# A change to a kernel

A Trainium2 kernel in Tile. Each change is traced through the code before it is run; then its result is given, and at the end why.

## The inputs

From the reference program:

~~~python
kernel_name = 'mk_adj_resnorm_d4_adj_512_0ef04c'
~~~

The reference program's inputs, by name, type and shape:

~~~text
x: float32 [128, 64, 512]
adj: float32 [128, 64, 64]
nodemask: bool [128, 64]
L0_gnn_W1: float32 [1024, 512]
L0_gnn_b1: float32 [1024]
L0_gnn_gamma: float32 [1024]
L0_gnn_beta: float32 [1024]
L0_gnn_W2: float32 [512, 1024]
L0_gnn_b2: float32 [512]
L1_gnn_w: float32 [512, 512]
L1_gnn_a: float32 [512]
L2_gnn_W1: float32 [512, 512]
L2_gnn_b1: float32 [512]
L2_gnn_W2: float32 [512, 512]
L2_gnn_b2: float32 [512]
L2_gnn_W3: float32 [512, 512]
L2_gnn_b3: float32 [512]
L3_gnn_W_qkv: float32 [512, 1536]
L3_gnn_W_out: float32 [512, 512]
L3_gnn_b_out: float32 [512]
~~~

## The kernel

This version passes the check below. Parts that the changes do not touch are left out, as marked.

~~~python
from contextlib import ExitStack, nullcontext
import concourse.bass as bass
import concourse.tile as tile
from concourse import mybir
from concourse.masks import make_identity
from concourse._compat import with_exitstack
FP = mybir.dt.float32
U8 = mybir.dt.uint8
AF = mybir.ActivationFunctionType
ALU = mybir.AluOpType
AX = mybir.AxisListType
P = 128
C = 64
D = 512
DH = 1024
HEADS = 8
G = 4
T = G * P
KD = D // P
Q = 256
EPS = 1e-5
BIG = 3.4028234663852886e38
LA = LD = LG = 0.33
B11, B21, B22, T1, T2, T3, T4 = range(7)
ORDER = (B11, T1, T2, B21, T3, B22, T4)
RING = 20
# ... lines 27 to 55 left out
):
    nc = tc.nc
    NT = x.shape[0]
    NPAIR = NT // P
    NGRP = NPAIR // G
    SCALE = 64 ** -0.5
    const = ctx.enter_context(tc.tile_pool(name="const", bufs=1))
    wring = ctx.enter_context(tc.tile_pool(name="wring", bufs=RING))
    xp = ctx.enter_context(tc.tile_pool(name="xp", bufs=3))
    big = ctx.enter_context(tc.tile_pool(name="big", bufs=8))
    sp = ctx.enter_context(tc.tile_pool(name="sp", bufs=3))
    work = ctx.enter_context(tc.tile_pool(name="work", bufs=7))
    grp = ctx.enter_context(tc.tile_pool(name="grp", bufs=2))
    small = ctx.enter_context(tc.tile_pool(name="small", bufs=4))
    dram = ctx.enter_context(tc.tile_pool(name="dram", bufs=1, space=bass.MemoryType.DRAM))
    ps_acc = ctx.enter_context(tc.tile_pool(name="ps_acc", bufs=4, space=bass.MemoryType.PSUM))
    ps_gt = ctx.enter_context(tc.tile_pool(name="ps_gt", bufs=4, space=bass.MemoryType.PSUM))
    ident = const.tile([P, P], FP, name="ident")
    make_identity(nc, ident)
    identc = const.tile([P, C], FP, name="identc")
    nc.vector.tensor_add(identc, ident[:, 0:C], ident[:, C:P])
    bones = const.tile([P, 2, C], FP, name="bones")
# ... lines 78 to 80 left out
    ones = const.tile([P, P], FP, name="ones")
    nc.vector.memset(ones, 1.0)
    eps_t = const.tile([P, 1], FP, name="eps_t")
    nc.vector.memset(eps_t, EPS)
    def load_group(q):
        g0 = q * 2 * G
        atc = grp.tile([P, G, C], FP, name=f"atc_{q}", tag="atc", bufs=3)
        nc.sync.dma_start(out=atc, in_=adjT[g0 : g0 + 2 * G].rearrange("(p g) e i -> (g e) p i", g=2))
        adn = grp.tile([P, G, C], FP, name=f"adn_{q}", tag="adn", bufs=2)
        nc.sync.dma_start(out=adn, in_=adj[g0 : g0 + 2 * G].rearrange("(p g) i e -> (g i) p e", g=2))
        wb = grp.tile([P, G, C], FP, name=f"wb_{q}", tag="wb", bufs=1)
        for h in range(2):
            nc.sync.dma_start(
                out=wb[h * C : (h + 1) * C],
                in_=adj[g0 : g0 + 2 * G, 0, :].rearrange("(p g) e -> g p e", g=2)[h].partition_broadcast(C),
            )
        xg = xp.tile([P, G, D], FP, name=f"x_{q}", tag="x")
        nc.sync.dma_start(
            out=xg, in_=x[q * T : (q + 1) * T, :].rearrange("(p t) d -> t p d", t=P)
        )
        atx = grp.tile([P, 2, C], FP, name=f"atx_{q}", tag="atx", bufs=3)
        for h in range(2):
            nc.sync.dma_start(
                out=atx[h * C : (h + 1) * C],
                in_=adjT[g0 : g0 + 2 * G].rearrange("(a z) e i -> z e a i", z=4)[1 + h],
            )
        return dict(q=q, atc=atc, atx=atx, adn=adn, wb=wb, x=xg)
    first = load_group(0)
    def load_row(src, n, name):
        t = const.tile([P, n], FP, name=name)
        nc.gpsimd.dma_start(out=t, in_=src.partition_broadcast(P))
        return t
    def load_col(src, n, name):
        t = const.tile([P, n], FP, name=name)
        nc.gpsimd.dma_start(out=t, in_=src.rearrange("(c p) -> p c", p=P))
        return t
    b1_bc = load_row(b1, DH, "b1_bc")
    ga_col = load_col(gamma, DH // P, "ga_col")
    be_col = load_col(beta, DH // P, "be_col")
# ... lines 120 to 124 left out
    wa_bc = const.tile([P, D], FP, name="wa_bc")
    bw_bc = const.tile([P, D], FP, name="bw_bc")
    mcol8 = const.tile([P, NPAIR], U8, name="mcol8")
    nc.gpsimd.dma_start(out=mcol8, in_=mask_col)
    mcol = const.tile([P, NPAIR], FP, name="mcol")
    nc.vector.tensor_copy(mcol, mcol8)
    mi8 = const.tile([P, NPAIR], U8, name="mi8")
    nc.gpsimd.dma_start(out=mi8, in_=mask_i)
    mi = const.tile([P, NPAIR], FP, name="mi")
    nc.vector.tensor_copy(mi, mi8)
    class Weight:
        def __init__(self, src, col0, name, halves=1, scaled=False):
            self.src, self.col0, self.name, self.halves, self.scaled = src, col0, name, halves, scaled
            self.kept = []
        def quad_src(self, u, k, n):
            r0, c0 = (u * 2 + k) * 2 * P, self.col0 + n * Q
            return self.src[r0 : r0 + 2 * P, c0 : c0 + Q].rearrange("(c p) n -> p c n", p=P)
        def tile(self, what, q, u):
            return wring.tile([P, 2, Q], FP, name=f"{self.name}{what}_{q}_{u}", tag="wq")
        def load(self, q, what, u):
            t = self.tile(f"w{what}", q, u)
            if what < 3 and not self.scaled:
                k, n = ((0, 0), (1, 0), (1, 1))[what]
                nc.sync.dma_start(out=t, in_=self.quad_src(u, k, n))
            else:
                nc.sync.dma_start(out=t, in_=self.kept[u][what])
            return t
        def load_quads(self):
            quads = []
            for u in range(self.halves):
                b = {}
                for k, n in ((0, 0), (0, 1), (1, 1), (1, 0)):
                    b[k, n] = self.tile(f"b{k}{n}", 0, u)
                    nc.sync.dma_start(out=b[k, n], in_=self.quad_src(u, k, n))
                quads.append(b)
            return quads
        def make(self, quads):
            got = [[None] * self.halves for _ in range(7)]
            if self.scaled:
                beta_times(quads)
            for u, b in enumerate(quads):
                if self.scaled:
                    for (k, n), t in b.items():
                        c0 = (u * 2 + k) * 2
                        g2 = ga_col[:, c0 : c0 + 2].unsqueeze(2).to_broadcast([P, 2, Q])
                        nc.vector.tensor_mul(t, t, g2)
                t1, t2, t3, t4 = (self.tile(f"t{n}", 0, u) for n in range(1, 5))
                nc.vector.tensor_sub(t1, b[0, 1], b[0, 0])
                nc.vector.tensor_sub(t2, b[1, 1], t1)
                nc.vector.tensor_sub(t3, b[1, 1], b[0, 1])
                nc.vector.tensor_sub(t4, b[1, 0], t2)
                made = {T1: t1, T2: t2, T3: t3, T4: t4}
                whole = {B11: b[0, 0], B21: b[1, 0], B22: b[1, 1]}
                kept = {}
                for what, t in (whole | made if self.scaled else made).items():
                    kept[what] = dram.tile([P, 2, Q], FP, name=f"{self.name}k{what}_{u}", tag=f"{self.name}k{what}_{u}")
                    nc.sync.dma_start(out=kept[what], in_=t)
                self.kept.append(kept)
                for what, t in (whole | made).items():
                    got[what][u] = t
            return got
    def beta_times(quads):
        bb = sp.tile([P, DH // P, P], FP, name="bb", tag="s")
        nc.vector.tensor_copy(bb, be_col.unsqueeze(2).to_broadcast([P, DH // P, P]))
        ps = ps_gt.tile([P, 2, Q], FP, name="bwps", tag="gt")
        for n in range(2):
            for c in range(DH // P):
                u, k, kc = c // 4, c // 2 % 2, c % 2
                nc.tensor.matmul(
                    ps[:, n, :], bb[:, c, :], quads[u][k, n][:, kc, :],
                    start=(c == 0 and n == 0), stop=(c == DH // P - 1), skip_group_check=True,
                )
        nc.scalar.copy(bw_bc, ps.rearrange("p n f -> p (n f)"))
    w_1 = [Weight(W1T, n * D, f"w1{'ab'[n]}") for n in range(2)]
    w_2 = Weight(W2T, 0, "w2", halves=2, scaled=True)
    w_g = [Weight(t, 0, f"gw{'abc'[n]}") for n, t in enumerate((gW1, gW2, gW3))]
    w_q, w_k, w_v = (Weight(Wqkv, n * D, f"w{'qkv'[n]}") for n in range(3))
    w_o = Weight(Wout, 0, "wo")
    class Stream:
        def __init__(self, uses):
            self.todo = []
            for wt, q in uses:
                if wt is None:
                    self.todo.append((wt, q, None, KD))
                elif q == 0:
                    self.todo.append((wt, q, None, 8 * wt.halves))
                else:
                    self.todo += [(wt, q, what, wt.halves) for what in ORDER]
            self.here = {}
            self.held = 0
        def pump(self):
            while self.todo and self.held + self.todo[0][3] <= RING:
                wt, q, what, n = self.todo.pop(0)
                if wt is None:
                    got = []
                    for c in range(KD):
                        t = wring.tile([P, D], FP, name=f"ww_{q}_{c}", tag="wq")
                        nc.sync.dma_start(out=t, in_=w[c * P : (c + 1) * P, :])
                        got.append(t)
                elif q == 0:
                    got = wt.load_quads()
                else:
                    got = [wt.load(q, what, u) for u in range(wt.halves)]
                self.here[wt, q, what] = got
                self.held += n
        def take(self, wt, q, what=None):
            self.pump()
            if wt is None:
                return self.here.pop((wt, q, None))
            if q > 0:
                return self.here.pop((wt, q, what))
            if (wt, q, None) in self.here:
                self.here[wt, q] = wt.make(self.here.pop((wt, q, None)))
            return self.here[wt, q][what]
        def done(self, wt, q, what=None):
            if wt is None:
                self.held -= KD
            elif q > 0:
                self.held -= wt.halves
            elif what == ORDER[-1]:
                self.held -= 8 * wt.halves
            self.pump()
    def make_wa():
        a_bc = work.tile([P, D], FP, name="a_bc", tag="w")
        nc.gpsimd.dma_start(out=a_bc, in_=a.partition_broadcast(P))
        wa_col = small.tile([P, KD], FP, name="wa_col", tag="wa_col", bufs=1)
        for c in range(KD):
            wr = work.tile([P, D], FP, name=f"wr_{c}", tag="w")
            nc.sync.dma_start(out=wr, in_=w[c * P : (c + 1) * P, :])
            prod = work.tile([P, D], FP, name=f"waprod_{c}", tag="w")
            nc.vector.tensor_mul(prod, wr, a_bc)
            nc.vector.reduce_sum(wa_col[:, c : c + 1], prod, axis=AX.X)
        dg = work.tile([P, KD, P], FP, name="wa_diag", tag="w")
        for c in range(KD):
            nc.vector.tensor_scalar_mul(dg[:, c, :], ident, wa_col[:, c : c + 1])
        ps = ps_gt.tile([P, D], FP, name="wa_ps", tag="gt")
        nc.tensor.matmul(ps, ones, dg.rearrange("p c d -> p (c d)"), start=True, stop=True)
        nc.scalar.copy(wa_bc, ps)
    def bcast(t, n):
        return t.unsqueeze(2).to_broadcast([P, n, C])
    def row2(t, c0):
        return t[:, c0 : c0 + Q].unsqueeze(1).to_broadcast([P, 2, Q])
    def rstd(mv, n, key):
        rs = small.tile([P, n], FP, name=f"rs_{key}", tag="rs")
        nc.scalar.activation(rs, mv[:, :, 1], AF.Sqrt, bias=eps_t)
        nc.vector.reciprocal(rs, rs)
        return rs
    def layer_norm(xg, key):
        mv = small.tile([P, G, 2], FP, name=f"mv_{key}", tag="mv")
        for p in range(G):
            st = small.tile([P, 6], FP, name=f"st_{key}_{p}", tag="st")
            nc.vector.bn_stats(st, xg[:, p, :])
            nc.vector.bn_aggr(mv[:, p, :], st)
        rs = rstd(mv, G, key)
        for p in range(G):
            nc.vector.tensor_scalar(
                xg[:, p, :], xg[:, p, :], mv[:, p, 0:1], rs[:, p : p + 1], ALU.subtract, ALU.mult
            )
    def graph_T(src, mat, dst, duo, key):
        ps = [ps_gt.tile([P, 4, 2, C], FP, name=f"gt_{key}_{duo}_{g}", tag="gt") for g in range(2)]
        for c in range(4):
            for p in range(2):
                for f in range(2):
                    for g in range(2):
                        rows, c0 = slice(g * C, (g + 1) * C), c * P + f * C
                        nc.tensor.matmul(
                            ps[g][f * C : (f + 1) * C, c, p, :],
                            src(2 * duo + p)[rows, c0 : c0 + C],
                            mat[rows, 2 * duo + p, :],
                            start=True, stop=True,
                        )
        o = dst[:, :, duo * Q : (duo + 1) * Q].rearrange("p c (a g i) -> p c a g i", a=2, g=2)
        for g in range(2):
            nc.scalar.copy(o[:, :, :, g, :], ps[g])
    last_add = {}
    def behind(key):
        return tc.issue_after(last_add[key]) if key in last_add else nullcontext()
    class Left:
        def __init__(self, key):
            self.key = key
            self.t = big.tile([P, KD, T], FP, name=f"aT_{key}", tag="big")
        def quad(self, m, k):
            return self.t[:, 2 * k : 2 * k + 2, m * Q : (m + 1) * Q]
        def sums(self):
            s = sp.tile([P, 3, 2, Q], FP, name=f"s_{self.key}", tag="s")
            s1, s2, s4 = (s[:, n] for n in range(3))
            s3 = self.quad(1, 0)
            nc.vector.tensor_add(s1, s3, self.quad(1, 1))
            nc.vector.tensor_sub(s2, s1, self.quad(0, 0))
            nc.vector.tensor_sub(s3, self.quad(0, 0), s3)
            nc.vector.tensor_sub(s4, self.quad(0, 1), s2)
            self.left = {
                B11: self.quad(0, 0), B21: self.quad(0, 1), B22: s4, T4: self.quad(1, 1),
                T1: s1, T2: s2, T3: s3,
            }
            return self
    def product(acc, lefts, wt_q, what, first, last, flipped):
        ws = stream.take(*wt_q, what)
        n_k = 2 * len(lefts)
        for blk in range(2):
            for i in range(n_k):
                left, wt = lefts[i // 2].left[what][:, i % 2], ws[i // 2][:, i % 2]
                if flipped:
                    lhsT, rhs = wt[:, blk * P : (blk + 1) * P], left
                else:
                    lhsT, rhs = left[:, blk * P : (blk + 1) * P], wt
                nc.tensor.matmul(
                    acc[:, blk, :], lhsT, rhs,
                    start=(first and blk == 0 and i == 0), stop=(last and i == n_k - 1),
                    skip_group_check=True,
                )
        stream.done(*wt_q, what)
    def multiply(lefts, wt_q, dst, key, flipped=False, res=None, before=None):
        acc = [ps_acc.tile([P, 2, Q], FP, name=f"{n}_{key}", tag="acc") for n in "ab"]
        def snap(ps, m, n, what):
            t = work.tile([P, 2, Q], FP, name=f"{what}_{key}", tag="w")
            if res is None:
                nc.scalar.copy(t, ps)
            else:
                nc.vector.tensor_add(t, ps, res(m, n))
            return t
        pa, pc = acc
        product(pa, lefts, wt_q, B11, True, False, flipped)
        if before is not None:
            before()
        s1 = snap(pa, 0, 0, "u1")
        product(pc, lefts, wt_q, T1, True, False, flipped)
        s5 = snap(pc, 1, 1, "u5")
        product(pa, lefts, wt_q, T2, False, False, flipped)
        s2 = snap(pa, 0, 1, "u2")
        yield
        pb = ps_acc.tile([P, 2, Q], FP, name=f"c_{key}", tag="acc")
        product(pb, lefts, wt_q, B21, True, True, flipped)
        nc.vector.tensor_add(dst(0, 0), pb, s1)
        product(pa, lefts, wt_q, T3, False, False, flipped)
        nc.vector.tensor_add(dst(1, 1), pa, s5)
        product(pc, lefts, wt_q, B22, False, True, flipped)
        last_add[key] = nc.vector.tensor_add(dst(0, 1), pc, s2).ins
        product(pa, lefts, wt_q, T4, False, True, flipped)
        if res is None:
            nc.scalar.copy(dst(1, 0), pa)
        else:
            nc.vector.tensor_add(dst(1, 0), pa, res(1, 0))
    def whole(gen):
        for _ in gen:
            pass
    def nat(t):
        return lambda m, n: t[:, 2 * m : 2 * m + 2, n * Q : (n + 1) * Q]
    def turned(t):
        return lambda m, n: t[:, 2 * n : 2 * n + 2, m * Q : (m + 1) * Q]
    def prepare(g):
        q, atc, adn, wb = g["q"], g["atc"], g["adn"], g["wb"]
        ht = grp.tile([P, G, C], FP, name=f"ht_{q}", tag="ht", bufs=1)
        nc.vector.tensor_scalar(ht, atc, 0.0, None, ALU.not_equal)
        hn = grp.tile([P, 2, G, C], FP, name=f"hn_{q}", tag="hn", bufs=1)
        nc.vector.tensor_scalar(hn[:, 0], adn, 0.0, None, ALU.not_equal)
        nc.vector.tensor_mul(hn[:, 1], hn[:, 0], wb)
        deg = small.tile([P, G], FP, name=f"deg_{q}", tag="deg")
        nc.vector.reduce_sum(deg, hn[:, 0], axis=AX.X)
        db = small.tile([P, 2, G], FP, name=f"db_{q}", tag="db")
        nc.vector.reduce_sum(db[:, 0], hn[:, 1], axis=AX.X)
        nc.vector.reduce_sum(db[:, 1], ht, axis=AX.X)
        rowsum = small.tile([P, G], FP, name=f"rowsum_{q}", tag="rowsum")
        nc.vector.reduce_sum(rowsum, adn, axis=AX.X)
        gt0 = small.tile([P, 2, G], FP, name=f"gt0_{q}", tag="gt0")
        nc.vector.tensor_scalar(gt0, db, 0.0, None, ALU.is_gt)
        inv = small.tile([P, 2, G], FP, name=f"inv_{q}", tag="inv")
        nc.vector.tensor_mul(inv, db, gt0)
        nc.vector.tensor_sub(inv, inv, gt0)
        nc.vector.tensor_scalar_add(inv, inv, 1.0)
        nc.vector.reciprocal(inv, inv)
        nc.vector.tensor_mul(inv, inv, gt0)
        cs = small.tile([P, G], FP, name=f"cs_{q}", tag="cs")
        nc.vector.tensor_mul(cs, inv[:, 0], deg)
        g["cs"], g["rowsum"] = cs, rowsum
        dg = grp.tile([P, G, C], FP, name=f"dg_{q}", tag="dg", bufs=1)
        nc.vector.tensor_mul(dg, identc.unsqueeze(1).to_broadcast([P, G, C]), bcast(inv[:, 0], G))
        hb = grp.tile([P, G, C], FP, name=f"hb_{q}", tag="hb", bufs=1)
        nc.vector.tensor_mul(hb, ht, bcast(inv[:, 1], G))
        rb_ps = ps_gt.tile([P, G, C], FP, name=f"rbps_{q}", tag="gt")
        nc.tensor.matmul(
            rb_ps.rearrange("p a t -> p (a t)"), bones.rearrange("p g j -> p (g j)"),
            dg.rearrange("p a t -> p (a t)"), start=True, stop=True,
        )
        rb = grp.tile([P, G, C], FP, name=f"rb_{q}", tag="rb", bufs=1)
        nc.scalar.copy(rb, rb_ps)
        sm = grp.tile([P, G, C], FP, name=f"smat_{q}", tag="smat", bufs=2)
        s_ps = [ps_gt.tile([P, G, C], FP, name=f"sps_{q}_{h}", tag="gt") for h in range(2)]
        for p in range(G):
            for h in range(2):
                rows = slice(h * C, (h + 1) * C)
                nc.tensor.matmul(s_ps[h][rows, p, :], ht[rows, p, :], hb[rows, p, :], start=True, stop=True)
        for h in range(2):
            rows = slice(h * C, (h + 1) * C)
            nc.vector.tensor_mul(sm[rows], s_ps[h][rows], rb[rows])
        g["sm"] = sm
    def prepare_masks(g):
        q = g["q"]
        mj = grp.tile([P, 2, 2, C], U8, name=f"mj_{q}", tag="mj", bufs=1)
# ... lines 424 to 428 left out
        mr = grp.tile([P, G, C], U8, name=f"mr_{q}", tag="mr", bufs=1)
# ... lines 430 to 434 left out
        neg = grp.tile([P, 2, 2, C], FP, name=f"neg_{q}", tag="neg", bufs=1)
# ... lines 436 to 440 left out
        m2 = grp.tile([P, G, C], FP, name=f"m2_{q}", tag="m2", bufs=1)
        nc.vector.tensor_mul(m2, mr, bcast(mcol[:, q * G : (q + 1) * G], G))
        adt = grp.tile([P, G, C], FP, name=f"adt_{q}", tag="adt", bufs=1)
# ... lines 444 to 446 left out
        nc.vector.scalar_tensor_tensor(adt, g["atc"], LG / LA, adt, ALU.mult, ALU.add)
        nc.vector.tensor_mul(adt, adt, m2)
        g["neg"], g["adt"] = neg, adt
    def first_half(g):
        q, xg = g["q"], g["x"]
# ... lines 452 to 457 left out
        h = [big.tile([P, 2, DH], FP, name=f"h_{q}_{m}", tag="big") for m in range(2)]
        for n in range(2):
            for _ in multiply(
                [left], (w_1[n], q),
                lambda m, k: h[m][:, :, n * D + k * Q : n * D + (k + 1) * Q],
                f"l0w1{n}_{q}",
                res=lambda m, k: row2(b1_bc, n * D + k * Q),
            ):
                yield "w1" + "ab"[n] + "1"
            yield "w1" + "ab"[n]
            if n == 0:
                st = small.tile([P, G, 2, 6], FP, name=f"sth_{q}", tag="sth", bufs=2)
            with behind(f"l0w1{n}_{q}"):
                for m in range(2):
                    hn = h[m][:, :, n * D : (n + 1) * D]
# ... lines 473 to 475 left out
            if n == 0:
                with behind(f"l0w10_{q}"):
                    for p in range(G):
                        nc.vector.scalar_tensor_tensor(xg[:, p, :], xg[:, p, :], 2.0, b2_bc, ALU.mult, ALU.add)
                    if q > 0:
                        constant(g)
                yield "resid"
        for m in range(2):
            mv = small.tile([P, 2, 2], FP, name=f"mvh_{q}_{m}", tag="mvh")
            for p in range(2):
                nc.vector.bn_aggr(mv[:, p, :], st[:, 2 * m + p].rearrange("p c s -> p (c s)"))
            rs = rstd(mv, 2, f"h_{q}_{m}")
            for p in range(2):
                nc.vector.tensor_scalar(
                    h[m][:, p, :], h[m][:, p, :], mv[:, p, 0:1], rs[:, p : p + 1], ALU.subtract, ALU.mult
                )
        yield "lnh"
        lefts = [Left(f"l0h{u}_{q}") for u in range(2)]
        for duo in range(2):
            for u in range(2):
                graph_T(
                    lambda p: h[p // 2][:, p % 2, u * D : (u + 1) * D], g["sm"], lefts[u].t, duo, f"l0h{u}_{q}"
                )
            if duo == 0:
                yield "c2a"
        for left in lefts:
            left.sums()
        yield "c2b"
        gen = multiply(lefts, (w_2, q), nat(xg), f"l0w2_{q}", res=nat(xg), before=(lambda: constant(g)) if q == 0 else None)
        next(gen)
        yield "w21"
        whole(gen)
        layer_norm(xg, f"l0_{q}")
        if q == 0:
            make_wa()
        s4 = small.tile([P, G], FP, name=f"s4_{q}", tag="s4")
        for p in range(G):
            prod = work.tile([P, D], FP, name=f"xwa_{q}_{p}", tag="w")
            nc.vector.scalar_tensor_tensor(
                prod, xg[:, p, :], 1.0, wa_bc, ALU.mult, ALU.mult, accum_out=s4[:, p : p + 1]
            )
        e = grp.tile([P, G, C], FP, name=f"e_{q}", tag="e", bufs=1)
        nc.vector.tensor_mul(e, identc.unsqueeze(1).to_broadcast([P, G, C]), bcast(s4, G))
        yield "w2"
        ss = ps_gt.tile([P, G, C], FP, name=f"ss_{q}", tag="gt")
        nc.tensor.matmul(
            ss.rearrange("p a i -> p (a i)"), bones.rearrange("p g j -> p (g j)"),
            e.rearrange("p a i -> p (a i)"), start=True, stop=True,
        )
        t = grp.tile([P, G, C], FP, name=f"t_{q}", tag="t", bufs=1)
        nc.vector.tensor_add(t, ss, bcast(s4, G))
        nc.scalar.activation(t, t, AF.Tanh, scale=0.125)
        nc.vector.scalar_tensor_tensor(t, t, 0.1, t, ALU.mult, ALU.max)
        nc.scalar.activation(t, t, AF.Exp, scale=8.0)
        tn = grp.tile([P, G, C], FP, name=f"tn_{q}", tag="tn", bufs=1)
        nc.vector.tensor_mul(tn, t, g["adn"])
        nc.vector.tensor_mul(t, t, g["atc"])
        r = small.tile([P, G], FP, name=f"r_{q}", tag="r")
# ... lines 534 to 542 left out
        for p in range(G):
            ps = ps_acc.tile([P, D], FP, name=f"l1w_{q}_{p}", tag="acc")
# ... lines 545 to 553 left out
        yield "p2"
    def constant(g):
        for p in range(G):
            nc.vector.scalar_tensor_tensor(
                g["x"][:, p, :], bw_bc, g["cs"][:, p : p + 1], g["x"][:, p, :], ALU.mult, ALU.add
            )
    def second_half(g):
        q, xg = g["q"], g["x"]
# ... lines 562 to 568 left out
        for _ in multiply([left], (w_g[0], q), turned(h1.t), f"l2a_{q}", flipped=True):
# ... lines 570 to 574 left out
        g2 = big.tile([P, G, D], FP, name=f"g2_{q}", tag="big")
        for _ in multiply([h1], (w_g[1], q), nat(g2), f"l2b_{q}"):
# ... lines 577 to 583 left out
        for c2 in range(2):
            ps = [ps_gt.tile([P, 2, G, C], FP, name=f"gth2_{q}_{c2}_{h}", tag="gt") for h in range(2)]
# ... lines 586 to 604 left out
        g3 = big.tile([P, G, D], FP, name=f"g3_{q}", tag="big")
        for _ in multiply([h2], (w_g[2], q), nat(g3), f"l2c_{q}"):
            yield "l2c1"
        yield "l2c"
        for duo in range(2):
            ps = [ps_gt.tile([P, D], FP, name=f"agg_{q}_{duo}_{p}", tag="gt") for p in range(2)]
# ... lines 611 to 624 left out
        for duo in range(2):
            ps = [ps_gt.tile([P, KD, 2, C], FP, name=f"xtp_{q}_{duo}_{h}", tag="gt") for h in range(2)]
# ... lines 627 to 639 left out
        qT = big.tile([P, KD, T], FP, name=f"qT_{q}", tag="big")
        for _ in multiply([left], (w_q, q), turned(qT), f"q_{q}", flipped=True):
            yield "q1"
        yield "q"
        kT = big.tile([P, KD, T], FP, name=f"kT_{q}", tag="big")
        for _ in multiply([left], (w_k, q), turned(kT), f"k_{q}", flipped=True):
# ... lines 646 to 649 left out
        v = big.tile([P, G, D], FP, name=f"v_{q}", tag="big")
        for _ in multiply([left], (w_v, q), nat(v), f"v_{q}"):
            yield "v1"
        yield "v"
        softmax(g, 0, probs[0], (0, 1))
        with behind(f"v_{q}"):
            softmax(g, 1, probs[1], (0,))
        yield "soft"
        with behind(f"l0w10_{q + 2}"):
            softmax(g, 1, probs[1], (1,))
        yield "soft2"
        left = Left(f"oT_{q}")
        for duo in range(2):
            attend(g, duo, probs[duo], v, left)
        yield "pv"
        left.sums()
        yield "osum"
        for _ in multiply([left], (w_o, q), nat(xg), f"wo_{q}", res=nat(xg)):
            yield "o1"
        layer_norm(xg, f"l3_{q}")
        nc.sync.dma_start(
            out=out[q * T : (q + 1) * T, :].rearrange("(p t) d -> t p d", t=P), in_=xg
        )
        yield "o"
    def scores(g, duo, qT, kT):
        q = g["q"]
        ps = [ps_gt.tile([P, 512], FP, name=f"dot_{q}_{duo}_{h2}", tag="gt") for h2 in range(2)]
        for hc in range(4):
            for gg in range(2):
                for p in range(2):
                    t0, c0 = (2 * duo + p) * P + gg * C, (2 * hc + gg) * C
                    for h2 in range(2):
                        rows = slice(h2 * C, (h2 + 1) * C)
                        nc.tensor.matmul(
                            ps[h2][p * C : (p + 1) * C, c0 : c0 + C],
                            qT[rows, hc, t0 : t0 + C],
                            kT[rows, hc, t0 : t0 + C],
                            start=True,
                            stop=True,
                        )
        ds = []
        for h2 in range(2):
            key = f"{q}_{duo}_{h2}"
            d = work.tile([P, 8, C], FP, name=f"sm_{key}", tag="w")
            nc.vector.scalar_tensor_tensor(
                d.rearrange("p (c g) j -> p c (g j)", g=2),
                ps[h2].rearrange("p (c t) -> p c t", c=4),
                SCALE,
                g["neg"][:, duo].rearrange("p g j -> p (g j)").unsqueeze(1).to_broadcast([P, 4, P]),
                ALU.mult,
                ALU.add,
            )
            ds.append(d)
        return ds
    def softmax(g, duo, ds, h2s):
        for h2 in h2s:
            d, key = ds[h2], f"{g['q']}_{duo}_{h2}"
            mx = small.tile([P, 8], FP, name=f"mx_{key}", tag="mx")
            nc.vector.reduce_max(mx, d, axis=AX.X)
            nc.vector.tensor_sub(d, d, bcast(mx, 8))
            nc.scalar.activation(d, d, AF.Exp)
            sm = small.tile([P, 8], FP, name=f"sum_{key}", tag="sum")
            nc.vector.reduce_sum(sm, d, axis=AX.X)
            nc.vector.reciprocal(sm, sm)
            nc.vector.tensor_mul(d, d, bcast(sm, 8))
    def attend(g, duo, probs, v, left):
        q = g["q"]
        ps = [ps_gt.tile([P, HEADS, C], FP, name=f"ptp_{q}_{duo}_{p}", tag="gt") for p in range(2)]
# ... lines 718 to 726 left out
        for p in range(2):
            pt = work.tile([P, HEADS, C], FP, name=f"pt_{q}_{duo}_{p}", tag="w")
# ... lines 729 to 732 left out
        ps = [ps_acc.tile([P, 4, 2, C], FP, name=f"pv_{q}_{duo}_{gg}", tag="acc") for gg in range(2)]
        for hc in range(4):
            for p in range(2):
                for h2 in range(2):
                    hd = 2 * hc + h2
                    for gg in range(2):
                        rows = slice(gg * C, (gg + 1) * C)
                        nc.tensor.matmul(
                            ps[gg][h2 * C : (h2 + 1) * C, hc, p, :],
                            v[rows, 2 * duo + p, hd * C : (hd + 1) * C],
                            pts[p][rows, h2 * 4 + hc, :],
                            start=True,
                            stop=True,
                        )
        o4 = left.t[:, :, duo * Q : (duo + 1) * Q].rearrange("p c (a g i) -> p c a g i", a=2, g=2)
        for gg in range(2):
            nc.scalar.mul(o4[:, :, :, gg, :], ps[gg], LA)
    order = """
        t.v1 a.c1 t.v b.gt t.soft a.w1a1 a.w1a t.soft2 a.resid b.l2a1 b.l2a a.w1b1 a.w1b t.pv a.lnh t.osum
        b.l2b1 a.c2a b.l2b a.c2b b.gb3 load a.w21 b.gh a.w2 b.l2c1 b.l2c a.ss t.o1 a.c3 b.agg t.o a.p1 b.xT
        a.p2 b.q1 b.q b.k1 prep b.k b.dots
    """.split()
    steps = range(NGRP + 2)
    used = {
        "a.w1a": w_1[0], "a.w1b": w_1[1], "a.w2": w_2, "a.p2": None, "b.l2a": w_g[0], "b.l2b": w_g[1],
        "b.l2c": w_g[2], "b.q": w_q, "b.k": w_k, "t.v": w_v, "t.o": w_o,
    }
    lag = {"a": 0, "b": 1, "t": 2}
    stream = Stream([
        (used[what], step - lag[what[0]])
        for step in steps for what in order
        if what in used and 0 <= step - lag[what[0]] < NGRP
    ])
    groups = {0: first}
    prepare(first)
    gens = {}
    for step in steps:
        if step < NGRP:
            gens["a", step] = first_half(groups[step])
            gens["b", step] = second_half(groups[step])
        for what in order:
            if what in ("load", "prep"):
                if step + 1 < NGRP:
                    if what == "load":
                        groups[step + 1] = load_group(step + 1)
                    else:
                        prepare(groups[step + 1])
                continue
            who, name = what.split(".")
            q = step - lag[who]
            if 0 <= q < NGRP:
                did = next(gens["a" if who == "a" else "b", q])
                assert did == name, (did, name)
        groups.pop(step - 2, None)
def kernel(
    x, adj, nodemask, L0_gnn_W1, L0_gnn_b1, L0_gnn_gamma, L0_gnn_beta, L0_gnn_W2, L0_gnn_b2,
    L1_gnn_w, L1_gnn_a, L2_gnn_W1, L2_gnn_b1, L2_gnn_W2, L2_gnn_b2, L2_gnn_W3, L2_gnn_b3,
    L3_gnn_W_qkv, L3_gnn_W_out, L3_gnn_b_out,
):
    import numpy as np
    import concourse.bacc as bacc
    from concourse.bass_utils import run_bass_kernel_spmd
    N, C_, D_ = np.shape(x)
    n_pair = N // 2
    mask = np.ascontiguousarray(nodemask).view(np.uint8)
    duos = mask.reshape(n_pair // 2, 2, 2, C)
    wqkv = np.asarray(L3_gnn_W_qkv).reshape(D, HEADS, 3, D // HEADS).transpose(0, 2, 1, 3)
    ins = dict(
        x=np.asarray(x).reshape(N * C, D),
        adj=adj,
        adjT=np.asarray(adj).transpose(0, 2, 1),
        mask_j=duos.transpose(1, 0, 2, 3).reshape(2, n_pair * C),
        mask_i=duos.transpose(1, 3, 0, 2).reshape(P, n_pair),
        mask_grp=mask.reshape(n_pair, 2, C).transpose(1, 0, 2).reshape(2, n_pair * C),
        mask_col=mask.reshape(n_pair, P).T,
        W1T=np.asarray(L0_gnn_W1).T,
        b1=L0_gnn_b1,
        gamma=L0_gnn_gamma,
        beta=L0_gnn_beta,
        W2T=np.asarray(L0_gnn_W2).T,
        b2=L0_gnn_b2,
        w=L1_gnn_w,
        a=L1_gnn_a,
        gW1=L2_gnn_W1,
        gb1=L2_gnn_b1,
        gW2=L2_gnn_W2,
        gb2=L2_gnn_b2,
        gW3=L2_gnn_W3,
        gb3=L2_gnn_b3,
        Wqkv=wqkv.reshape(D, 3 * D),
        Wout=L3_gnn_W_out,
        bout=L3_gnn_b_out,
    )
    nc = bacc.Bacc("TRN2", target_bir_lowering=False, num_devices=1)
    arrays, args = {}, {}
    for name, v in ins.items():
        v = np.ascontiguousarray(v)
        arrays[f"in_{name}_dram"] = v
        args[name] = nc.dram_tensor(
            f"in_{name}_dram", v.shape, mybir.dt.from_np(v.dtype), kind="ExternalInput"
        ).ap()
    args["out"] = nc.dram_tensor("out_0_dram", (N * C, D), FP, kind="ExternalOutput").ap()
    with tile.TileContext(nc) as tc:
        kernel_body(tc, **args)
    r = run_bass_kernel_spmd(nc, [arrays], core_ids=[0])
    return r.results[0]["out_0_dram"].reshape(N, C, D)
~~~

## The check

Each version is built for the chip and then run in the instruction-level simulator with its race detector on. The run must end, and the outputs must be finite and agree with the reference within bounds. A version can fail by a data race, a semaphore race, a deadlock, NaN or inf, wrong values, a read of memory that it has not written, or a refusal by the build. The simulator fills memory that was never written with NaN and refuses most reads of bytes that still belong to an earlier tile. Tile gives a tile its slot at its first write; tiles of one tag take their slots in the order in which the code first writes them, while other ready work may be reordered; a deadlock over slots is found when the kernel is built.

## Change 1, to the kernel above

~~~diff
--- before.py
+++ after.py
@@ -85,15 +85,15 @@
     def load_group(q):
         g0 = q * 2 * G
         atc = grp.tile([P, G, C], FP, name=f"atc_{q}", tag="atc", bufs=3)
-        nc.sync.dma_start(out=atc, in_=adjT[g0 : g0 + 2 * G].rearrange("(p g) e i -> (g e) p i", g=2))
-        adn = grp.tile([P, G, C], FP, name=f"adn_{q}", tag="adn", bufs=2)
-        nc.sync.dma_start(out=adn, in_=adj[g0 : g0 + 2 * G].rearrange("(p g) i e -> (g i) p e", g=2))
         wb = grp.tile([P, G, C], FP, name=f"wb_{q}", tag="wb", bufs=1)
         for h in range(2):
             nc.sync.dma_start(
                 out=wb[h * C : (h + 1) * C],
                 in_=adj[g0 : g0 + 2 * G, 0, :].rearrange("(p g) e -> g p e", g=2)[h].partition_broadcast(C),
             )
+        adn = grp.tile([P, G, C], FP, name=f"adn_{q}", tag="adn", bufs=2)
+        nc.sync.dma_start(out=adn, in_=adj[g0 : g0 + 2 * G].rearrange("(p g) i e -> (g i) p e", g=2))
+        nc.sync.dma_start(out=atc, in_=adjT[g0 : g0 + 2 * G].rearrange("(p g) e i -> (g e) p i", g=2))
         xg = xp.tile([P, G, D], FP, name=f"x_{q}", tag="x")
         nc.sync.dma_start(
             out=xg, in_=x[q * T : (q + 1) * T, :].rearrange("(p t) d -> t p d", t=P)
@@ -158,43 +158,56 @@
                     nc.sync.dma_start(out=b[k, n], in_=self.quad_src(u, k, n))
                 quads.append(b)
             return quads
-        def make(self, quads):
-            got = [[None] * self.halves for _ in range(7)]
-            if self.scaled:
-                beta_times(quads)
-            for u, b in enumerate(quads):
-                if self.scaled:
-                    for (k, n), t in b.items():
-                        c0 = (u * 2 + k) * 2
-                        g2 = ga_col[:, c0 : c0 + 2].unsqueeze(2).to_broadcast([P, 2, Q])
-                        nc.vector.tensor_mul(t, t, g2)
-                t1, t2, t3, t4 = (self.tile(f"t{n}", 0, u) for n in range(1, 5))
-                nc.vector.tensor_sub(t1, b[0, 1], b[0, 0])
-                nc.vector.tensor_sub(t2, b[1, 1], t1)
-                nc.vector.tensor_sub(t3, b[1, 1], b[0, 1])
-                nc.vector.tensor_sub(t4, b[1, 0], t2)
-                made = {T1: t1, T2: t2, T3: t3, T4: t4}
-                whole = {B11: b[0, 0], B21: b[1, 0], B22: b[1, 1]}
-                kept = {}
-                for what, t in (whole | made if self.scaled else made).items():
-                    kept[what] = dram.tile([P, 2, Q], FP, name=f"{self.name}k{what}_{u}", tag=f"{self.name}k{what}_{u}")
-                    nc.sync.dma_start(out=kept[what], in_=t)
-                self.kept.append(kept)
-                for what, t in (whole | made).items():
-                    got[what][u] = t
-            return got
-    def beta_times(quads):
-        bb = sp.tile([P, DH // P, P], FP, name="bb", tag="s")
-        nc.vector.tensor_copy(bb, be_col.unsqueeze(2).to_broadcast([P, DH // P, P]))
-        ps = ps_gt.tile([P, 2, Q], FP, name="bwps", tag="gt")
-        for n in range(2):
-            for c in range(DH // P):
-                u, k, kc = c // 4, c // 2 % 2, c % 2
-                nc.tensor.matmul(
-                    ps[:, n, :], bb[:, c, :], quads[u][k, n][:, kc, :],
-                    start=(c == 0 and n == 0), stop=(c == DH // P - 1), skip_group_check=True,
-                )
-        nc.scalar.copy(bw_bc, ps.rearrange("p n f -> p (n f)"))
+        def keep(self, u, tiles, queue):
+            kept = {}
+            for what, t in tiles.items():
+                kept[what] = dram.tile([P, 2, Q], FP, name=f"{self.name}k{what}_{u}", tag=f"{self.name}k{what}_{u}")
+                queue.dma_start(out=kept[what], in_=t)
+            self.kept.append(kept)
+        def make(self, quads, engine):
+            (b,) = quads
+            t1, t2, t3, t4 = (self.tile(f"t{n}", 0, 0) for n in range(1, 5))
+            engine.tensor_sub(t1, b[0, 1], b[0, 0])
+            engine.tensor_sub(t2, b[1, 1], t1)
+            engine.tensor_sub(t3, b[1, 1], b[0, 1])
+            engine.tensor_sub(t4, b[1, 0], t2)
+            made = {T1: t1, T2: t2, T3: t3, T4: t4}
+            self.keep(0, made, nc.sync)
+            return {what: [t] for what, t in ({B11: b[0, 0], B21: b[1, 0], B22: b[1, 1]} | made).items()}
+        def make_scaled(self):
+            self.raw = []
+            for u in range(2):
+                b = big.tile([P, 4, 2, Q], FP, name=f"{self.name}b_{u}", tag="big")
+                for n, (k, m) in enumerate(((0, 0), (0, 1), (1, 1), (1, 0))):
+                    nc.sync.dma_start(out=b[:, n], in_=self.quad_src(u, k, m))
+                self.raw.append(b)
+            for u in range(2):
+                s = big.tile([P, 4, 2, Q], FP, name=f"{self.name}s_{u}", tag="big")
+                t = big.tile([P, 4, 2, Q], FP, name=f"{self.name}t_{u}", tag="big")
+                for n, k in enumerate((0, 0, 1, 1)):
+                    for c in range(2):
+                        f = (u * 2 + k) * 2 + c
+                        nc.scalar.mul(s[:, n, c], self.raw[u][:, n, c], ga_col[:, f : f + 1])
+                nc.gpsimd.tensor_sub(t[:, 0], s[:, 1], s[:, 0])
+                nc.gpsimd.tensor_sub(t[:, 1], s[:, 2], t[:, 0])
+                nc.gpsimd.tensor_sub(t[:, 2], s[:, 2], s[:, 1])
+                nc.gpsimd.tensor_sub(t[:, 3], s[:, 3], t[:, 1])
+                self.keep(u, {
+                    B11: s[:, 0], B21: s[:, 3], B22: s[:, 2],
+                    T1: t[:, 0], T2: t[:, 1], T3: t[:, 2], T4: t[:, 3],
+                }, nc.gpsimd)
+        def beta_times(self):
+            bb = sp.tile([P, DH // P, P], FP, name="bb", tag="s")
+            nc.vector.tensor_copy(bb, be_col.unsqueeze(2).to_broadcast([P, DH // P, P]))
+            ps = ps_gt.tile([P, 2, Q], FP, name="bwps", tag="gt")
+            for n in range(2):
+                for c in range(DH // P):
+                    u, k, kc = c // 4, c // 2 % 2, c % 2
+                    nc.tensor.matmul(
+                        ps[:, n, :], bb[:, c, :], self.raw[u][:, ((0, 1), (3, 2))[k][n], kc, :],
+                        start=(c == 0 and n == 0), stop=(c == DH // P - 1), skip_group_check=True,
+                    )
+            nc.scalar.copy(bw_bc, ps.rearrange("p n f -> p (n f)"))
     w_1 = [Weight(W1T, n * D, f"w1{'ab'[n]}") for n in range(2)]
     w_2 = Weight(W2T, 0, "w2", halves=2, scaled=True)
     w_g = [Weight(t, 0, f"gw{'abc'[n]}") for n, t in enumerate((gW1, gW2, gW3))]
@@ -206,22 +219,25 @@
             for wt, q in uses:
                 if wt is None:
                     self.todo.append((wt, q, None, KD))
-                elif q == 0:
-                    self.todo.append((wt, q, None, 8 * wt.halves))
+                elif q == 0 and not wt.scaled:
+                    self.todo.append((wt, q, None, 8))
                 else:
                     self.todo += [(wt, q, what, wt.halves) for what in ORDER]
             self.here = {}
             self.held = 0
         def pump(self):
             while self.todo and self.held + self.todo[0][3] <= RING:
-                wt, q, what, n = self.todo.pop(0)
+                wt, q, what, n = self.todo[0]
+                if wt is not None and what is not None and len(wt.kept) < wt.halves:
+                    break
+                self.todo.pop(0)
                 if wt is None:
                     got = []
                     for c in range(KD):
                         t = wring.tile([P, D], FP, name=f"ww_{q}_{c}", tag="wq")
                         nc.sync.dma_start(out=t, in_=w[c * P : (c + 1) * P, :])
                         got.append(t)
-                elif q == 0:
+                elif what is None:
                     got = wt.load_quads()
                 else:
                     got = [wt.load(q, what, u) for u in range(wt.halves)]
@@ -231,18 +247,20 @@
             self.pump()
             if wt is None:
                 return self.here.pop((wt, q, None))
-            if q > 0:
+            if q > 0 or wt.scaled:
                 return self.here.pop((wt, q, what))
             if (wt, q, None) in self.here:
-                self.here[wt, q] = wt.make(self.here.pop((wt, q, None)))
+                self.here[wt, q] = wt.make(
+                    self.here.pop((wt, q, None)), nc.gpsimd if wt is w_1[1] else nc.vector
+                )
             return self.here[wt, q][what]
         def done(self, wt, q, what=None):
             if wt is None:
                 self.held -= KD
-            elif q > 0:
+            elif q > 0 or wt.scaled:
                 self.held -= wt.halves
             elif what == ORDER[-1]:
-                self.held -= 8 * wt.halves
+                self.held -= 8
             self.pump()
     def make_wa():
         a_bc = work.tile([P, D], FP, name="a_bc", tag="w")
@@ -264,19 +282,20 @@
         return t.unsqueeze(2).to_broadcast([P, n, C])
     def row2(t, c0):
         return t[:, c0 : c0 + Q].unsqueeze(1).to_broadcast([P, 2, Q])
-    def rstd(mv, n, key):
+    def rstd(mv, n, key, part=None):
         rs = small.tile([P, n], FP, name=f"rs_{key}", tag="rs")
-        nc.scalar.activation(rs, mv[:, :, 1], AF.Sqrt, bias=eps_t)
-        nc.vector.reciprocal(rs, rs)
+        at = slice(0, n) if part is None else slice(part[0], part[-1] + 1)
+        nc.scalar.activation(rs[:, at], mv[:, at, 1], AF.Sqrt, bias=eps_t)
+        nc.vector.reciprocal(rs[:, at], rs[:, at])
         return rs
-    def layer_norm(xg, key):
+    def layer_norm(xg, key, pairs=range(G)):
         mv = small.tile([P, G, 2], FP, name=f"mv_{key}", tag="mv")
-        for p in range(G):
+        for p in pairs:
             st = small.tile([P, 6], FP, name=f"st_{key}_{p}", tag="st")
             nc.vector.bn_stats(st, xg[:, p, :])
             nc.vector.bn_aggr(mv[:, p, :], st)
-        rs = rstd(mv, G, key)
-        for p in range(G):
+        rs = rstd(mv, G, key, pairs)
+        for p in pairs:
             nc.vector.tensor_scalar(
                 xg[:, p, :], xg[:, p, :], mv[:, p, 0:1], rs[:, p : p + 1], ALU.subtract, ALU.mult
             )
@@ -334,7 +353,7 @@
                     skip_group_check=True,
                 )
         stream.done(*wt_q, what)
-    def multiply(lefts, wt_q, dst, key, flipped=False, res=None, before=None):
+    def multiply(lefts, wt_q, dst, key, flipped=False, res=None):
         acc = [ps_acc.tile([P, 2, Q], FP, name=f"{n}_{key}", tag="acc") for n in "ab"]
         def snap(ps, m, n, what):
             t = work.tile([P, 2, Q], FP, name=f"{what}_{key}", tag="w")
@@ -345,8 +364,6 @@
             return t
         pa, pc = acc
         product(pa, lefts, wt_q, B11, True, False, flipped)
-        if before is not None:
-            before()
         s1 = snap(pa, 0, 0, "u1")
         product(pc, lefts, wt_q, T1, True, False, flipped)
         s5 = snap(pc, 1, 1, "u5")
@@ -500,14 +517,14 @@
                 yield "c2a"
         for left in lefts:
             left.sums()
+        if q == 0:
+            constant(g)
         yield "c2b"
-        gen = multiply(lefts, (w_2, q), nat(xg), f"l0w2_{q}", res=nat(xg), before=(lambda: constant(g)) if q == 0 else None)
+        gen = multiply(lefts, (w_2, q), nat(xg), f"l0w2_{q}", res=nat(xg))
         next(gen)
         yield "w21"
         whole(gen)
         layer_norm(xg, f"l0_{q}")
-        if q == 0:
-            make_wa()
         s4 = small.tile([P, G], FP, name=f"s4_{q}", tag="s4")
         for p in range(G):
             prod = work.tile([P, D], FP, name=f"xwa_{q}_{p}", tag="w")
@@ -666,10 +683,15 @@
         yield "osum"
         for _ in multiply([left], (w_o, q), nat(xg), f"wo_{q}", res=nat(xg)):
             yield "o1"
-        layer_norm(xg, f"l3_{q}")
-        nc.sync.dma_start(
-            out=out[q * T : (q + 1) * T, :].rearrange("(p t) d -> t p d", t=P), in_=xg
-        )
+        o = out[q * T : (q + 1) * T, :].rearrange("(p t) d -> t p d", t=P)
+        if q < NGRP - 1:
+            layer_norm(xg, f"l3_{q}")
+            nc.sync.dma_start(out=o, in_=xg)
+        else:
+            for m in range(2):
+                pairs = range(2 * m, 2 * m + 2)
+                layer_norm(xg, f"l3_{q}_{m}", pairs)
+                nc.sync.dma_start(out=o[:, pairs[0] : pairs[-1] + 1], in_=xg[:, pairs[0] : pairs[-1] + 1])
         yield "o"
     def scores(g, duo, qT, kT):
         q = g["q"]
@@ -747,43 +769,61 @@
         o4 = left.t[:, :, duo * Q : (duo + 1) * Q].rearrange("p c (a g i) -> p c a g i", a=2, g=2)
         for gg in range(2):
             nc.scalar.mul(o4[:, :, :, gg, :], ps[gg], LA)
+    start = """
+        a0.c1 a0.w1a1 w2 a0.w1a a0.resid a0.w1b1 load1 a0.w1b a0.lnh bw wa prep1 a1.c1 a1.w1a1 a1.w1a
+        a0.c2a a0.c2b a0.w21 a0.w2 a1.resid a1.w1b1 a1.w1b a1.lnh a0.ss a0.c3 a0.p1 a0.p2
+        a1.c2a a1.c2b load2 a1.w21 b0.gt a1.w2 b0.l2a1 b0.l2a a1.ss b0.l2b1 a1.c3 b0.l2b b0.gb3 b0.gh a1.p1
+        a1.p2 b0.l2c1 b0.l2c b0.agg prep2 a2.c1 a2.w1a1 a2.w1a a2.resid b0.xT b0.q1 b0.q b0.k1 b0.k b0.dots
+    """.split()
     order = """
-        t.v1 a.c1 t.v b.gt t.soft a.w1a1 a.w1a t.soft2 a.resid b.l2a1 b.l2a a.w1b1 a.w1b t.pv a.lnh t.osum
-        b.l2b1 a.c2a b.l2b a.c2b b.gb3 load a.w21 b.gh a.w2 b.l2c1 b.l2c a.ss t.o1 a.c3 b.agg t.o a.p1 b.xT
-        a.p2 b.q1 b.q b.k1 prep b.k b.dots
+        t.v1 a.c1 t.v b.gt t.soft a.w1a1 a.w1a t.soft2 a.resid b.l2a1 b.l2a a.w1b1 a.w1b t.pv a.lnh
+        t.osum b.l2b1 a.c2a b.l2b a.c2b b.gb3 load a.w21 b.gh a.w2 b.l2c1 b.l2c a.ss t.o1 a.c3 b.agg t.o a.p1
+        b.xT a.p2 b.q1 b.q b.k1 prep b.k b.dots
     """.split()
-    steps = range(NGRP + 2)
+    lag = {"a": 0, "b": 1, "t": 2}
+    todo = []
+    for what in start:
+        who, dot, name = what.partition(".")
+        if dot:
+            todo.append((who[0], int(who[1:]), name))
+        else:
+            todo.append((what.rstrip("12") if what != "w2" else what, int(what[-1]) if what[-1] in "12" else 0, None))
+    for step in range(2, NGRP + 2):
+        for what in order:
+            who, dot, name = what.partition(".")
+            q = step - lag[who] if dot else step + 1
+            if 0 <= q < NGRP and (who, q, name) not in todo:
+                todo.append((who, q, name or None))
     used = {
-        "a.w1a": w_1[0], "a.w1b": w_1[1], "a.w2": w_2, "a.p2": None, "b.l2a": w_g[0], "b.l2b": w_g[1],
-        "b.l2c": w_g[2], "b.q": w_q, "b.k": w_k, "t.v": w_v, "t.o": w_o,
+        ("a", "w1a"): w_1[0], ("a", "w1b"): w_1[1], ("a", "w2"): w_2, ("a", "p2"): None, ("b", "l2a"): w_g[0],
+        ("b", "l2b"): w_g[1], ("b", "l2c"): w_g[2], ("b", "q"): w_q, ("b", "k"): w_k, ("b", "v"): w_v,
+        ("b", "o"): w_o,
     }
-    lag = {"a": 0, "b": 1, "t": 2}
-    stream = Stream([
-        (used[what], step - lag[what[0]])
-        for step in steps for what in order
-        if what in used and 0 <= step - lag[what[0]] < NGRP
-    ])
+    todo = [("b" if who == "t" else who, q, name) for who, q, name in todo]
+    stream = Stream([(used[who, name], q) for who, q, name in todo if (who, name) in used])
+    def after_matmuls():
+        last = next(i for i in reversed(nc.cur_bb.bb.instructions) if i.engine == mybir.EngineType.PE)
+        return tc.issue_after(last)
     groups = {0: first}
     prepare(first)
     gens = {}
-    for step in steps:
-        if step < NGRP:
-            gens["a", step] = first_half(groups[step])
-            gens["b", step] = second_half(groups[step])
-        for what in order:
-            if what in ("load", "prep"):
-                if step + 1 < NGRP:
-                    if what == "load":
-                        groups[step + 1] = load_group(step + 1)
-                    else:
-                        prepare(groups[step + 1])
-                continue
-            who, name = what.split(".")
-            q = step - lag[who]
-            if 0 <= q < NGRP:
-                did = next(gens["a" if who == "a" else "b", q])
-                assert did == name, (did, name)
-        groups.pop(step - 2, None)
+    for who, q, name in todo:
+        if who == "load":
+            groups[q] = load_group(q)
+        elif who == "prep":
+            prepare(groups[q])
+        elif who == "w2":
+            w_2.make_scaled()
+        elif who == "bw":
+            w_2.beta_times()
+        elif who == "wa":
+            make_wa()
+        else:
+            if (who, q) not in gens:
+                gens[who, q] = (first_half if who == "a" else second_half)(groups[q])
+            with after_matmuls() if (who, q, name) in todo[: len(start)] else nullcontext():
+                did = next(gens[who, q])
+            assert did == name, (did, name)
 def kernel(
     x, adj, nodemask, L0_gnn_W1, L0_gnn_b1, L0_gnn_gamma, L0_gnn_beta, L0_gnn_W2, L0_gnn_b2,
     L1_gnn_w, L1_gnn_a, L2_gnn_W1, L2_gnn_b1, L2_gnn_W2, L2_gnn_b2, L2_gnn_W3, L2_gnn_b3,
~~~

### Trace

1. The hunks, in order.
 - `load_group`: the `atc` DMA moves behind `wb` and `adn`; same tags.
 - `Weight`: `make` takes one half and an `engine`. `make_scaled` puts raw, scaled and derived W2 blocks in tag `big` and writes the scaled and derived ones to DRAM with `keep` on the gpsimd queue. `beta_times` becomes a method reading `self.raw`.
 - `Stream`: scaled weights are always loaded from `kept`; `pump` breaks while `kept` is missing; held counts change.
 - `rstd`/`layer_norm`: subsets of pairs.
 - `multiply`: `before` removed; `constant(g)` for q 0 moves to c2b; `make_wa` moves to its own step.
 - Output of the last group in two halves.
 - Scheduling: a `start` list, a flat `todo`, and `after_matmuls`.

2. `load_group`. `atc`, `adn` and `wb` have separate tags, so the order of first writes inside each tag is unchanged. All readers are in `prepare` or later.

3. W2 indices. `raw[u][:, n]` holds blocks (0,0),(0,1),(1,1),(1,0). The scale uses k = (0,0,1,1) and `f = (u * 2 + k) * 2 + c`; the last is u=1,k=1,c=1, f=7, inside the 8 columns of `ga_col`. The old t1 = b01-b00 is s1-s0; t2 = b11-t1 is s2-t[0]; t3 is s2-s1; t4 = b10-t2 is s3-t[1]. The kept map has B21 = s3 and B22 = s2. `beta_times` picks `((0, 1), (3, 2))[k][n]`: (1,0) gives 3 and (1,1) gives 2. It reads the unscaled blocks, as the old one did before its multiply. Values agree.

4. Operands. `nc.scalar.mul` takes a `[P,1]` column from SBUF; the Trainium skill gives ACTIVATE's scale as an immediate or a per-partition pointer. The GpSimd subtractions touch SBUF only. `beta_times` starts only at c=0,n=0; the Trainium skill says `first_mm` clears the whole bank's bits, so n=1, c=0 overwrites and later ones add. Legal.

5. Do the `big` slots run out? Each W2 tile is 4*2*256*4 = 8 KiB, the same as `Left` and `h`. At step `w2`, the printed first writes are: the a0 left, raw0, raw1, s0, t0, s1, t1: seven of eight. `h` is first written by `dst(0, 0)` after the `w1a1` yield, hence after `w2`. h0 takes the eighth; h1 is ninth. It needs a slot back, for example that of s0 or t0, whose last accesses are subtractions and `keep` DMAs. Those depend on raw loads, `ga_col` and the scalar multiplies, none on h1. Slots come from a free pool, so the still-live left does not block h1.

6. Later `big` occupancy. The raws end at `bw`, before a1.c1. At a0.c2a the printed tiles are h0, h1, the a1 left, two a1 h and two a0 lefts: seven. By a1.c2a, a0's h and lefts have ended. At b0.q..dots: left, qT, kT, plus the a2 left and two h: six. Allocations in the left-out lines of `first_half` and `second_half` are not counted.

7. Tag `s`, three buffers. At a0.c2b the a1 left holds one and two a0 lefts take two: exactly three, with `bb` already finished. At a1.c2b there are two; b0's left is summed later as the third, and its successor comes after a1.w2 releases both. Step 2 keeps the earlier pattern. In the `start` list no wait points forward.

8. Ring. The first pump holds w1a 8 + w1b 8 = 16; the a1.w1a entries break until `make` fills `kept`. After it, four single loads bring 20: w1a 8, w1b quads 4, a1 loads 4, w1b derived tiles 4. When T4 of w1a ends, held is 12; three more a1 loads make 15, then W2 B11 17 and T1 19. `make_scaled` was traced before that, so `kept` has two entries. The w1b derived tiles are first written after these W2 loads: can that close a cycle? The W2 loads need the gpsimd `keep` DMAs, and those precede the w1b subtractions in gpsimd code order and need none of them. No cycle.

9. Keys. `take` for scaled q=0 pops `(wt, 0, what)`, which `pump` sets. Other q=0 weights still use `(wt, 0, None)` and then the dict, with one-element lists that `ws[i // 2]` accepts since their lefts have length one. Each use in `todo` finishes before the next weight begins, since no pair such as a1.w21/b0.gt/a1.w2 contains another stream use. With all earlier uses done, the head always fits, and every q>0 weight is made at q=0 earlier.

10. Generator sequence. a0 runs c1 w1a1 w1a resid w1b1 w1b lnh c2a c2b w21 w2 ss c3 p1 p2; a1 the same; b0 runs gt to dots without gaps, then `t.v1` at step 2. a2's c1, w1a1, w1a and resid are skipped later by `not in todo`. `load` at step 2 has q=3. Parsing gives ("load",1), ("prep",1), and "w2" with q=2, which its branch ignores. Yield labels left out in both halves must keep their old relative order, and the list does.

11. Moved reads. `constant` for q 0 at c2b follows `bw`, `prepare(first)` and resid, and precedes the residual reads in `snap`. For q 1 at a1.resid, `bw` and prep1 are earlier. `wa_bc` is written in `wa`, before a0.w2 reads it. `cs_1` comes from prep1.

12. Group buffers. load1 needs wb_0, read in `prepare(first)`; load2 needs wb_1 (prep1) and adn_0, whose last printed read is in a0.ss; both precede it. prep2 writes sm_2 before b0.xT: any use of sm in xT is in left-out lines, not guessed. x_3 waits for b0.o exactly as earlier, because that relative order is unchanged.

13. Engine order. `after_matmuls` ties the PE instructions of each generator block in `start` behind the last traced PE instruction, a backward edge only; matmuls from `prepare(first)` exist for the first call. PSUM: each suspended multiply holds two of four `acc` banks and later one more. The code order can be satisfied.

14. Work tag. Four score tiles from b0.dots plus three snaps of v make seven of seven, the same as earlier. `make_wa` runs with no multiply suspended.

15. Last group. `mv` and `rs` are written and read only at `at`, so the unwritten columns are not touched. Half m=0's DMA reads pairs 0-1 while m=1 writes pairs 2-3: disjoint bytes.

16. Weighing. Nothing traced fails. The riskiest new access is h1's ninth `big` slot; `self.keep(u, {` gives its predecessors a last read that depends on nothing later. Remaining risk lies in left-out lines and in builder behaviour with the nested ordering contexts. The forecast is a pass.

Verdict before the run: it passes the check (chance of passing: 84 in 100).

### Result

The version passed the check.

## Why change 1 passed

A near version read memory that it had not written, or went out of bounds:

~~~text
RuntimeError: Attempt to read data for sbuf tensor bw_bc_131 (id: 25) accessed memory that's uninitialized
~~~

From that version to this one:

~~~diff
--- before.py
+++ after.py
@@ -495,8 +495,7 @@
                     for p in range(G):
                         nc.vector.scalar_tensor_tensor(xg[:, p, :], xg[:, p, :], 2.0, b2_bc, ALU.mult, ALU.add)
+                    if q > 0:
+                        constant(g)
                 yield "resid"
-        with behind(f"l0w10_{q}"):
-            constant(g)
-        yield "const"
         for m in range(2):
             mv = small.tile([P, 2, 2], FP, name=f"mvh_{q}_{m}", tag="mvh")
@@ -519,4 +518,6 @@
         for left in lefts:
             left.sums()
+        if q == 0:
+            constant(g)
         yield "c2b"
         gen = multiply(lefts, (w_2, q), nat(xg), f"l0w2_{q}", res=nat(xg))
@@ -770,11 +771,11 @@
             nc.scalar.mul(o4[:, :, :, gg, :], ps[gg], LA)
     start = """
-        a0.c1 a0.w1a1 w2 a0.w1a a0.resid a0.w1b1 load1 a0.w1b a0.const0 bw wa prep1 a1.c1 a1.w1a1 a1.w1a
-        a0.c2a a0.c2b a0.w21 a0.w2 a1.resid a1.w1b1 a1.w1b a1.const a1.lnh a0.ss a0.c3 a0.p1 a0.p2
+        a0.c1 a0.w1a1 w2 a0.w1a a0.resid a0.w1b1 load1 a0.w1b a0.lnh bw wa prep1 a1.c1 a1.w1a1 a1.w1a
+        a0.c2a a0.c2b a0.w21 a0.w2 a1.resid a1.w1b1 a1.w1b a1.lnh a0.ss a0.c3 a0.p1 a0.p2
         a1.c2a a1.c2b load2 a1.w21 b0.gt a1.w2 b0.l2a1 b0.l2a a1.ss b0.l2b1 a1.c3 b0.l2b b0.gb3 b0.gh a1.p1
         a1.p2 b0.l2c1 b0.l2c b0.agg prep2 a2.c1 a2.w1a1 a2.w1a a2.resid b0.xT b0.q1 b0.q b0.k1 b0.k b0.dots
-    """.replace("a0.const0", "a0.const a0.lnh").split()
+    """.split()
     order = """
-        t.v1 a.c1 t.v b.gt t.soft a.w1a1 a.w1a t.soft2 a.resid b.l2a1 b.l2a a.w1b1 a.w1b t.pv a.const a.lnh
+        t.v1 a.c1 t.v b.gt t.soft a.w1a1 a.w1a t.soft2 a.resid b.l2a1 b.l2a a.w1b1 a.w1b t.pv a.lnh
         t.osum b.l2b1 a.c2a b.l2b a.c2b b.gb3 load a.w21 b.gh a.w2 b.l2c1 b.l2c a.ss t.o1 a.c3 b.agg t.o a.p1
         b.xT a.p2 b.q1 b.q b.k1 prep b.k b.dots
@@ -801,4 +802,7 @@
     todo = [("b" if who == "t" else who, q, name) for who, q, name in todo]
     stream = Stream([(used[who, name], q) for who, q, name in todo if (who, name) in used])
+    def after_matmuls():
+        last = next(i for i in reversed(nc.cur_bb.bb.instructions) if i.engine == mybir.EngineType.PE)
+        return tc.issue_after(last)
     groups = {0: first}
     prepare(first)
@@ -818,5 +822,6 @@
             if (who, q) not in gens:
                 gens[who, q] = (first_half if who == "a" else second_half)(groups[q])
-            did = next(gens[who, q])
+            with after_matmuls() if (who, q, name) in todo[: len(start)] else nullcontext():
+                did = next(gens[who, q])
             assert did == name, (did, name)
 def kernel(
~~~

The place most easily broken is the first read of `bw_bc`. This change takes `beta_times` out of `make` and gives it its own step `bw`, so `constant(g)` must be traced later. The rule, from code and message: a read traced before the only writer, `nc.scalar.copy(bw_bc, ...)`, gets no dependency on it and finds bytes never written.

The near version called `constant(g)` for every group just before `yield "const"`. Its `start` expanded to `a0.w1b a0.const a0.lnh bw wa`, so the read for group 0 came two steps before `bw`. Its message names `bw_bc_131` as uninitialized, which fits that read.

In the passing version group 0 skips it at resid through `if q > 0:` and calls it under `if q == 0:` before `yield "c2b"`. The list has `a0.lnh bw wa ... a0.c2a a0.c2b`, so the writer is traced first and Tile can make the read wait. Group 1 reads at `a1.resid`, also after `bw`. In the kernel before the change, `before()` ran after the B11 product, whose `take` had called `make` and so `beta_times`.

The added `after_matmuls` only adds ordering between matmuls and does not supply that write.

On a chip. No chip run of this version is shown, and a pass in the simulator leaves that open.

The trace in hindsight. Step 11 decided it: `constant` for q 0 at c2b follows `bw`, and for q 1 it follows at `a1.resid`. For group 0 that is exactly the order the near version lacked (its `a1.const` already came after `bw`), though step 16 ranked h1's ninth `big` slot as riskier. The recounts hold: seven `big` tiles at `w2`, ring counts 16, 20, 12, 15, 17, 19, and a largest `f` of 7. Steps 5, 6, 7 and 12 lean partly on left-out lines for the lefts, their sums and the readers of `sm`. The pass settles the build's slot doubts and the nested ordering contexts left open in step 16.

To carry over. When a change turns a producer that ran inside another call into its own step in a hand-written order, find every reader's step and confirm that the producer's step is listed earlier for the first group, not only for later ones.
